# A change to a kernel

A Trainium2 kernel in Tile for eight cores. Each change is traced through the code before it is run; then its result is given, and at the end why.

## The inputs

From the reference program:

~~~python
kernel_name = 'mk_vit_tower_d1_tok_img1024_r4_d8f67f'
~~~

The reference program's inputs, by name, type and shape, before any split over the cores:

~~~text
x: bfloat16 [16, 3, 96, 96]
L0_tok_W: bfloat16 [256, 768]
L0_tok_b: bfloat16 [256]
L0_tok_class_token: bfloat16 [1, 1, 256]
L0_tok_pos_embedding: bfloat16 [1, 37, 256]
L0_attn_w_q: bfloat16 [256, 256]
L0_attn_w_k: bfloat16 [256, 256]
L0_attn_w_v: bfloat16 [256, 256]
L0_attn_w_o: bfloat16 [256, 256]
L0_attn_rel_emb: bfloat16 [65, 16]
L0_ffn_gate_w: bfloat16 [32, 256]
L0_ffn_gate_bias: bfloat16 [32]
L0_ffn_w_gate: bfloat16 [32, 128, 256]
L0_ffn_w_up: bfloat16 [32, 128, 256]
L0_ffn_w_down: bfloat16 [32, 256, 128]
L0_ffn_sh_gate: bfloat16 [256, 256]
L0_ffn_sh_up: bfloat16 [256, 256]
L0_ffn_sh_down: bfloat16 [256, 256]
~~~

## The kernel

This version passes the check below. Lines that stand in the diff are not repeated here, as marked.

~~~python
import numpy as np
import ml_dtypes
from concourse import mybir
import concourse.bass as bass
ALL = ("core_a", "core_b", "hbm")
ACT = mybir.ActivationFunctionType
# ... lines 7 to 12 stand in the diff
T = 74
def input_shard_spec():
    return {
        "x": (ALL, None, None, None),
        "L0_ffn_w_gate": (ALL, None, None),
        "L0_ffn_w_up": (ALL, None, None),
        "L0_ffn_w_down": (ALL, None, None),
    }
def _tables():
    cb = np.zeros((128, 384), np.float32)
    p = np.arange(128)
    cb[:, 0:128] = np.eye(128)
    cb[p, 128 + (p ^ 1)] = 1.0
    cb[p, 256 + p // 16] = 1.0
    t = np.arange(T)
    for j in range(L):
        cb[j, 266 + t] = (t % L == j)
    cb[37, 266 + t] = (t % L >= 1)
    cb[38, 266 + t] = (t % L == 0)
    k = np.arange(L)
    cb[:L, 340:340 + L] = np.where(k[:, None] <= k[None, :], 0.0, -1e30)
    cf = np.zeros((128, 152), np.float32)
    d = p % 16
    inv = (1.0 / np.float32(10000.0) ** (np.arange(0, 16, 2, dtype=np.float32) / 16)).astype(np.float32)
    ang = (t // 2).astype(np.float32)[None, :] * inv[d // 2][:, None]
    cf[:, 0:T] = np.cos(ang)
    cf[:, T:2 * T] = np.sin(ang) * np.where(d % 2 == 0, -1.0, 1.0)[:, None]
    for e in range(2):
        cf[:, 148 + e] = ((p // 16) % 2 == e)
    return cb.astype(ml_dtypes.bfloat16), cf
def kernel(tc, ins, outs):
    nc = tc.nc
    out = outs[0]
    G = [list(range(8))]
# ... lines 47 to 65 stand in the diff
        pb = tile([39, 256], BF, "pb")
# ... lines 67 to 107 stand in the diff
            if ev[0] % 2:
                nc.vector.tensor_copy(out=o, in_=i)
            else:
# ... lines 111 to 384 stand in the diff
            cc.wait_inc(cc.sems[0], inc, acquire=[fin[:]])
        nc.sync.dma_start(out=out.rearrange("(r b) s d -> (b s) r d", b=2), in_=fin[:])
~~~

## The check

Each version is built for the chip and then run in the instruction-level simulator with its race detector on. The run must end, and the outputs must be finite and agree with the reference within bounds. A version can fail by a data race, a semaphore race, a deadlock, NaN or inf, wrong values, a read of memory that it has not written, or a refusal by the build. The simulator fills memory that was never written with NaN and refuses most reads of bytes that still belong to an earlier tile. Tile gives a tile its slot at its first write; tiles of one tag take their slots in the order in which the code first writes them, while other ready work may be reordered; a deadlock over slots is found when the kernel is built. The race detector takes semaphore waits and drains, with what follows from them, as order. Queue order serves between TensorE's matmuls and transposes, except in the row-tile case below; on another engine it does not order a compute instruction's write after an earlier compute instruction's read, whatever the distance. It also counts as data races, when nothing orders them, two engines on one PSUM bank and 32-partition quadrant, reads included; two matmuls from different row tiles of one tiling mode into one bank and quadrant; and two Pool instructions in which different Q7 cores both read or both write the same 16 partitions, the cores being counted from each operand's start partition. A wait on an engine's compute instruction covers its earlier compute instructions. Most reads of SBUF or PSUM bytes last written under another tensor's name are refused, padding included.

## Change 1, to the kernel above

~~~diff
--- before.py
+++ after.py
@@ -7,6 +7,7 @@
 OP = mybir.AluOpType
 AX = mybir.AxisListType
 BF = mybir.dt.bfloat16
+HF = mybir.dt.float16
 F32 = mybir.dt.float32
 RANGES = [(0, 12), (12, 12), (24, 13)]
 L = 37
@@ -47,19 +48,23 @@
     cb_np, cf_np = _tables()
     cb_d = nc.inline_tensor(cb_np)
     cf_d = nc.inline_tensor(cf_np)
-    with tc.sbuf_pool(name="sb", bufs=1) as sb:
+    with tc.sbuf_pool(name="sb", bufs=1) as sb, tc.psum_pool(name="ps", bufs=1) as ps:
         def tile(shape, dt, name):
             return sb.tile(shape, dt, name=name)
-        xr = tile([128, 2, L, 16], BF, "xr")
-        nc.gpsimd.memset(xr[:], 0.0)
+        def bank(tag, bufs=1):
+            return ps.tile([128, 512], F32, name=tag, bufs=bufs)
+        wn = tile([128, 2, 768], BF, "wn")
+        nc.sync.dma_start(out=wn[:], in_=ins["L0_tok_W"].rearrange("(a p) k -> p a k", p=128))
         cb = tile([128, 384], BF, "cb")
         nc.scalar.dma_start(out=cb[:], in_=cb_d[:])
-        wn = tile([128, 2, 768], BF, "wn")
-        nc.sync.dma_start(out=wn[:], in_=ins["L0_tok_W"].rearrange("(a p) k -> p a k", p=128))
+        eps = tile([T, 1], F32, "eps")
+        xr = tile([128, 2, L, 16], BF, "xr")
+        nc.vector.memset(xr[:, :, 0, :], 0.0)
+        nc.vector.memset(xr[32:64, :, 1:L, 0:8].bitcast(F32), 0.0)
         x = ins["x"]
-        for b in range(2):
-            for c in range(3):
-                eng = nc.sync if (3 * b + c) % 2 == 0 else nc.scalar
+        for c in range(3):
+            for b in range(2):
+                eng = nc.sync if b == 0 else nc.scalar
                 eng.dma_start(
                     out=xr[16 * c:16 * c + 16, b, 1:L, :].rearrange("p (g n) w -> p g (n w)", g=6),
                     in_=x[b, c].rearrange("(g p) w -> p g w", p=16))
@@ -67,41 +72,46 @@
         nc.gpsimd.dma_start(out=pb[0:37, :], in_=ins["L0_tok_pos_embedding"][0])
         nc.gpsimd.dma_start(out=pb[37:38, :], in_=ins["L0_tok_b"].rearrange("(a d) -> a d", a=1))
         nc.gpsimd.dma_start(out=pb[38:39, :], in_=ins["L0_tok_class_token"][0])
+        qn = {}
+        for i, w in enumerate("qkvo"):
+            qn[w] = tile([128, 2, 256], BF, "w%sn" % w)
+        for w, eng in zip("qkv", (nc.sync, nc.sync, nc.scalar)):
+            eng.dma_start(out=qn[w][:], in_=ins["L0_attn_w_" + w].rearrange("(a p) k -> p a k", p=128))
+        egn = tile([128, 4, 256], BF, "egn")
+        eun = tile([128, 4, 256], BF, "eun")
+        edn = tile([128, 4, 2, 128], BF, "edn")
+        nc.sync.dma_start(out=egn[:], in_=ins["L0_ffn_w_gate"].rearrange("e i h -> i e h"))
+        nc.sync.dma_start(out=eun[:], in_=ins["L0_ffn_w_up"].rearrange("e i h -> i e h"))
+        nc.sync.dma_start(out=edn[:], in_=ins["L0_ffn_w_down"].rearrange("e (a p) i -> p e a i", p=128))
         relx = tile([73, 16], BF, "relx")
         nc.gpsimd.memset(relx[:], 0.0)
         rel = ins["L0_attn_rel_emb"]
         nc.gpsimd.dma_start(out=relx[0:4, :], in_=rel[0:1, :].to_broadcast([4, 16]))
         nc.gpsimd.dma_start(out=relx[4:69, :], in_=rel[:, :])
-        qn = {}
-        for i, w in enumerate("qkvo"):
-            qn[w] = tile([128, 2, 256], BF, "w%sn" % w)
-            (nc.sync if i % 2 == 0 else nc.scalar).dma_start(
-                out=qn[w][:], in_=ins["L0_attn_w_" + w].rearrange("(a p) k -> p a k", p=128))
         cf = tile([128, 152], F32, "cf")
-        nc.scalar.dma_start(out=cf[:], in_=cf_d[:])
+        nc.gpsimd.dma_start(out=cf[:], in_=cf_d[:])
+        nc.sync.dma_start(out=qn["o"][:], in_=ins["L0_attn_w_o"].rearrange("(a p) k -> p a k", p=128))
         gwn = tile([32, 256], BF, "gwn")
         nc.sync.dma_start(out=gwn[:], in_=ins["L0_ffn_gate_w"][:, :])
         gbias = tile([T, 32], BF, "gbias")
-        nc.scalar.dma_start(out=gbias[:], in_=ins["L0_ffn_gate_bias"].rearrange("(a e) -> a e", a=1).to_broadcast([T, 32]))
-        egn = tile([128, 4, 256], BF, "egn")
-        eun = tile([128, 4, 256], BF, "eun")
-        edn = tile([128, 4, 2, 128], BF, "edn")
-        nc.sync.dma_start(out=egn[:], in_=ins["L0_ffn_w_gate"].rearrange("e i h -> i e h"))
-        nc.scalar.dma_start(out=eun[:], in_=ins["L0_ffn_w_up"].rearrange("e i h -> i e h"))
-        nc.sync.dma_start(out=edn[:], in_=ins["L0_ffn_w_down"].rearrange("e (a p) i -> p e a i", p=128))
+        nc.sync.dma_start(out=gbias[:], in_=ins["L0_ffn_gate_bias"].rearrange("(a e) -> a e", a=1).to_broadcast([T, 32]))
         sgn = tile([128, 2, 256], BF, "sgn")
         sun = tile([128, 2, 256], BF, "sun")
         sdn = tile([128, 2, 256], BF, "sdn")
-        nc.scalar.dma_start(out=sgn[:], in_=ins["L0_ffn_sh_gate"].rearrange("(a p) k -> p a k", p=128))
+        nc.sync.dma_start(out=sgn[:], in_=ins["L0_ffn_sh_gate"].rearrange("(a p) k -> p a k", p=128))
         nc.sync.dma_start(out=sun[:], in_=ins["L0_ffn_sh_up"].rearrange("(a p) k -> p a k", p=128))
-        nc.scalar.dma_start(out=sdn[:], in_=ins["L0_ffn_sh_down"].rearrange("(a p) k -> p a k", p=128))
+        nc.sync.dma_start(out=sdn[:], in_=ins["L0_ffn_sh_down"].rearrange("(a p) k -> p a k", p=128))
+        dummy = tile([1, 2], F32, "dummy")
+        nc.gpsimd.memset(dummy[:], 0.0)
+        nc.scalar.activation(dummy[:, 0:1], dummy[:, 1:2], ACT.Exp)
         ident = cb[:, 0:128]
-        eps = tile([T, 1], F32, "eps")
-        nc.vector.memset(eps[:], 1e-5)
-        ones = tile([37, 32], BF, "ones")
-        nc.vector.memset(ones[:], 1.0)
+        mhalf = tile([T, 1], F32, "mhalf")
+        nc.gpsimd.memset(mhalf[:], -0.5)
+        ones = tile([37, 2], HF, "ones")
+        nc.gpsimd.memset(ones[:], 1.0)
         sbf = tile([37, 1280], BF, "sbf")
         nc.gpsimd.memset(sbf[:, 1184:1280], 0.0)
+        identh = tile([128, 128], HF, "identh")
         ev = [0]
         def evac(o, i):
             ev[0] += 1
@@ -111,274 +121,286 @@
                 nc.scalar.copy(o, i)
         def mm(o, l, r, s, e):
             nc.tensor.matmul(o, lhsT=l, rhs=r, start=s, stop=e, skip_group_check=True)
-        with tc.psum_pool(name="psA", bufs=1) as ps:
-            wT = tile([112, 8, 256], BF, "wT")
-            for b in range(2):
-                nc.vector.tensor_copy(out=xr[64:112, b, :, 0:8], in_=xr[0:48, b, :, 8:16])
-            for jp in range(4):
-                pt = ps.tile([128, 512], F32, name="pt", bufs=3)
-                nc.vector.memset(pt[32:64, :], 0.0)
-                for s in range(2):
-                    for jj in range(2):
-                        for a in range(2):
-                            j = 8 * s + 2 * jp + jj
-                            mm(pt[64 * s:64 * s + 48, jj * 256 + a * 128:jj * 256 + a * 128 + 128], wn[:, a, j::16], ident, jj + a == 0, jj + a == 2)
-                evac(wT[:, 2 * jp:2 * jp + 2, :].rearrange("p a d -> p (a d)"), pt[0:112, :])
-            ph = ps.tile([T, 256], F32, name="ph")
-            mm(ph[:], cb[0:39, 266:340], pb[:], True, False)
-            for j in range(8):
-                mm(ph[:], xr[0:112, :, :, j].rearrange("p b n -> p (b n)"), wT[:, j, :], False, j == 7)
-            h = tile([T, 256], F32, "h")
-            nc.scalar.copy(h[:], ph[:])
-            def layernorm(src, nm):
-                st = tile([T, 6], F32, nm + "st")
-                mv = tile([T, 2], F32, nm + "mv")
-                rs = tile([T, 1], F32, nm + "rs")
-                hn = tile([T, 256], BF, nm + "hn")
-                nc.vector.bn_stats(out=st[:], in_=src)
-                nc.vector.bn_aggr(out=mv[:], in_=st[:])
-                ln = tile([T, 1], F32, nm + "ln")
-                nc.scalar.activation(ln[:], mv[:, 1:2], ACT.Ln, bias=eps[:])
-                nc.scalar.activation(rs[:], ln[:], ACT.Exp, scale=-0.5)
-                nc.vector.tensor_scalar(out=hn[:], in0=src, scalar1=mv[:, 0:1], scalar2=rs[:], op0=OP.subtract, op1=OP.mult)
-                return hn
-            def transposed(hn, nm, pool):
-                pt = pool.tile([128, 512], F32, name="pt", bufs=3)
-                for a in range(2):
-                    mm(pt[:, a * T:(a + 1) * T], hn[:, a * 128:(a + 1) * 128], ident[0:T, 0:T], a == 0, a == 1)
-                hT = tile([128, 2, T], BF, nm)
-                nc.vector.tensor_copy(out=hT[:].rearrange("p a (q b) -> p a b q", b=2), in_=pt[:, 0:2 * T].rearrange("p (a b q) -> p a b q", a=2, b=2))
-                return hT
-            qkT = {}
-            for w in "qk":
-                qkT[w] = tile([128, 2, 2, 2, 128], BF, "w%sT" % w)
+        def layernorm(src, nm):
+            st = tile([T, 6], F32, nm + "st")
+            mv = tile([T, 2], F32, nm + "mv")
+            ve = tile([T, 1], F32, nm + "ve")
+            rs = tile([T, 1], F32, nm + "rs")
+            hn = tile([T, 256], HF, nm + "hn")
+            nc.vector.bn_stats(out=st[:], in_=src)
+            nc.vector.bn_aggr(out=mv[:], in_=st[:])
+            nc.vector.tensor_scalar(out=ve[:], in0=mv[:, 1:2], scalar1=1e-5, scalar2=None, op0=OP.add)
+            nc.gpsimd.tensor_tensor(out=rs[:], in0=ve[:], in1=mhalf[:], op=OP.pow)
+            nc.vector.tensor_scalar(out=hn[:], in0=src, scalar1=mv[:, 0:1], scalar2=rs[:], op0=OP.subtract, op1=OP.mult)
+            return hn
+        wT = tile([112, 8, 256], BF, "wT")
+        pts = []
+        for jp in range(4):
+            pt = bank("pt", 3) if jp < 3 else bank("E")
+            nc.vector.memset(pt[32:64, :], 0.0)
+            pts.append(pt)
+        nc.vector.tensor_copy(out=identh[:], in_=ident)
+        for jp in range(4):
+            pt = pts[jp]
+            for s in range(2):
+                for jj in range(2):
+                    for a in range(2):
+                        j = 8 * s + 2 * jp + jj
+                        mm(pt[64 * s:64 * s + 48, jj * 256 + a * 128:jj * 256 + a * 128 + 128], wn[:, a, j::16], ident, jj + a == 0, jj + a == 2)
+            evac(wT[:, 2 * jp:2 * jp + 2, :].rearrange("p a d -> p (a d)"), pt[0:112, :])
+        for b in range(2):
+            nc.vector.tensor_copy(out=xr[64:112, b, :, 0:8], in_=xr[0:48, b, :, 8:16])
+        phb = bank("A")
+        ph = phb[0:T, 0:256]
+        mm(ph, cb[0:39, 266:340], pb[:], True, False)
+        for j in range(8):
+            mm(ph, xr[0:112, :, :, j].rearrange("p b n -> p (b n)"), wT[:, j, :], False, j == 7)
+        hn = layernorm(ph, "l1")
+        h = tile([T, 256], F32, "h")
+        nc.scalar.copy(h[:], ph)
+        hT = tile([128, 2, T], HF, "hT")
+        pt = bank("A")
+        for a in range(2):
+            mm(pt[:, a * T:(a + 1) * T], hn[:, a * 128:(a + 1) * 128], identh[0:T, 0:T], a == 0, a == 1)
+        nc.vector.tensor_copy(out=hT[:].rearrange("p a (q b) -> p a b q", b=2), in_=pt[:, 0:2 * T].rearrange("p (a b q) -> p a b q", a=2, b=2))
+        qkT = {}
+        for w in "qk":
+            qkT[w] = tile([128, 2, 2, 2, 128], HF, "w%sT" % w)
+            for cc in range(2):
+                pt = bank("pt", 3)
+                for hf in range(2):
+                    mm(pt[:, hf * 256:(hf + 1) * 256], qn[w][:, hf, cc * 128:(cc + 1) * 128], cb[:, 0:256], hf == 0, hf == 1)
+                o = qkT[w][:, cc].rearrange("p a b d -> p (a b d)")
+                if w == "q":
+                    nc.scalar.mul(o, pt[:], 0.25)
+                else:
+                    evac(o, pt[:])
+        wvT = tile([128, 2, 256], HF, "wvT")
+        pt = bank("pt", 3)
+        for cc in range(2):
+            for a in range(2):
+                mm(pt[:, cc * 256 + a * 128:cc * 256 + a * 128 + 128], qn["v"][:, a, cc * 128:(cc + 1) * 128], ident, cc + a == 0, cc + a == 2)
+        evac(wvT[:].rearrange("p a d -> p (a d)"), pt[:])
+        pA, pB, pv = bank("B"), bank("C"), bank("D")
+        for v, pq in enumerate((pA, pB)):
+            for i, (w, hf) in enumerate((("q", 0), ("q", 1), ("k", 0), ("k", 1))):
                 for cc in range(2):
-                    pt = ps.tile([128, 512], F32, name="pt", bufs=3)
-                    for hf in range(2):
-                        mm(pt[:, hf * 256:(hf + 1) * 256], qn[w][:, hf, cc * 128:(cc + 1) * 128], cb[:, 0:256], hf == 0, hf == 1)
-                    o = qkT[w][:, cc].rearrange("p a b d -> p (a b d)")
-                    if w == "q":
-                        nc.scalar.mul(o, pt[:], 0.25)
-                    else:
-                        evac(o, pt[:])
-            wvT = tile([128, 2, 256], BF, "wvT")
-            pt = ps.tile([128, 512], F32, name="pt", bufs=3)
+                    mm(pq[:, i * T:(i + 1) * T], qkT[w][:, cc, hf, v, :], hT[:, cc, :], i + cc == 0, i == 3 and cc == 1)
+        for b in range(2):
             for cc in range(2):
-                for a in range(2):
-                    mm(pt[:, cc * 256 + a * 128:cc * 256 + a * 128 + 128], qn["v"][:, a, cc * 128:(cc + 1) * 128], ident, cc + a == 0, cc + a == 2)
-            evac(wvT[:].rearrange("p a d -> p (a d)"), pt[:])
-            woM = tile([128, 2, 2, 256], BF, "woM")
-            pt = ps.tile([128, 512], F32, name="pt", bufs=3)
-            for hf in range(2):
-                for a in range(2):
-                    mm(pt[:, hf * 256 + a * 128:hf * 256 + a * 128 + 128], qn["o"][:, a, hf * 128:(hf + 1) * 128], ident, hf + a == 0, hf + a == 2)
-            for e in range(2):
-                nc.vector.tensor_scalar(out=woM[:, :, e, :], in0=pt[:].rearrange("p (a d) -> p a d", a=2), scalar1=cf[:, 148 + e:149 + e], scalar2=None, op0=OP.mult)
-            relT = tile([128, 73], BF, "relT")
-            pr = ps.tile([128, 512], F32, name="pt", bufs=3)
-            relx8 = tile([73, 8, 16], BF, "relx8")
-            nc.vector.tensor_copy(out=relx8[:], in_=relx[:, :].unsqueeze(1).to_broadcast([73, 8, 16]))
-            mm(pr[:, 0:73], relx8[:].rearrange("p a d -> p (a d)"), ident[0:73, 0:73], True, True)
-            evac(relT[:], pr[:, 0:73])
-            RT = tile([37, L, 32], BF, "RT")
-            for q0 in range(0, L, 16):
-                n = min(16, L - q0)
-                pr = ps.tile([128, 512], F32, name="pt", bufs=3)
-                for q in range(q0, q0 + n):
-                    mm(pr[0:37, (q - q0) * 32:(q - q0 + 1) * 32], ident[0:73, 36 - q:73 - q], relx[:, :].unsqueeze(1).to_broadcast([73, 2, 16]), q == q0, q == q0 + n - 1)
-                evac(RT[:, q0:q0 + n, :].rearrange("p a d -> p (a d)"), pr[0:37, 0:n * 32])
-            gwT = tile([128, 2, 32], BF, "gwT")
-            pr = ps.tile([128, 512], F32, name="pt", bufs=3)
-            for a in range(2):
-                mm(pr[:, a * 32:(a + 1) * 32], gwn[:, a * 128:(a + 1) * 128], ident[0:32, 0:32], a == 0, a == 1)
-            evac(gwT[:].rearrange("p a d -> p (a d)"), pr[:, 0:64])
-            hn = layernorm(ph[:], "l1")
-            hT = transposed(hn, "hT1", ps)
-            pA = ps.tile([128, 4, T], F32, name="pA")
-            pB = ps.tile([128, 4, T], F32, name="pB")
-            for v, pq in enumerate((pA, pB)):
-                for i, (w, hf) in enumerate((("q", 0), ("q", 1), ("k", 0), ("k", 1))):
-                    for cc in range(2):
-                        mm(pq[:, i, :], qkT[w][:, cc, hf, v, :], hT[:, cc, :], i + cc == 0, i == 3 and cc == 1)
-            pv = ps.tile([37, 2, 256], F32, name="pv")
-            for b in range(2):
-                for cc in range(2):
-                    mm(pv[:, b, :], hT[:, cc, b::2], wvT[:, cc, :], b + cc == 0, b + cc == 2)
-            V = tile([37, 2, 256], BF, "V")
-            nc.scalar.copy(V[:], pv[:])
-            t1 = tile([128, 4, T], F32, "t1")
-            t2 = tile([128, 4, T], F32, "t2")
-            qk = tile([128, 4, T], BF, "qk")
-            nc.vector.tensor_tensor(out=t1[:], in0=pA[:], in1=cf[:, 0:T].unsqueeze(1).to_broadcast([128, 4, T]), op=OP.mult)
-            nc.vector.tensor_tensor(out=t2[:], in0=pB[:], in1=cf[:, T:2 * T].unsqueeze(1).to_broadcast([128, 4, T]), op=OP.mult)
-            nc.vector.tensor_tensor(out=qk[:], in0=t1[:], in1=t2[:], op=OP.add)
-            QBD = tile([128, L, 2, 8, 2], BF, "QBD")
-            for hf in range(2):
-                nc.vector.tensor_tensor(
-                    out=QBD[:, :, hf], in0=qk[:, hf, :].rearrange("p (q b) -> p q b", b=2).unsqueeze(2).to_broadcast([128, L, 8, 2]),
-                    in1=cb[:, 256:264].unsqueeze(1).unsqueeze(3).to_broadcast([128, L, 8, 2]), op=OP.mult)
-        with tc.psum_pool(name="psB", bufs=1) as ps:
-            S = []
-            for r, (q0, n) in enumerate(RANGES):
-                s = ps.tile([37, 13, 32], F32, name="S%d" % r)
-                S.append(s)
-                mm(s[:, 0:n, :], ident[0:37, 0:37], cb[0:37, 340 + q0:340 + q0 + n].unsqueeze(2).to_broadcast([37, n, 32]), True, False)
-            for r, (q0, n) in enumerate(RANGES):
-                for q in range(q0, q0 + n):
-                    mm(S[r][:, q - q0, :], relT[:, 36 - q:73 - q], QBD[:, q].rearrange("p a c b -> p (a c b)"), False, False)
-                for b in range(2):
-                    for hf in range(2):
-                        mm(S[r][:, 0:n, :].rearrange("p q (a c b) -> p q a c b", a=2, b=2)[:, :, hf, :, b],
-                           qk[:, 2 + hf, b::2], QBD[:, q0:q0 + n, hf, :, b], False, False)
-                o = sbf[:, q0 * 32:(q0 + n) * 32]
-                i = S[r][:, 0:n, :].rearrange("p q c -> p (q c)")
-                if r == 1:
-                    nc.scalar.copy(o, i)
-                else:
-                    nc.vector.tensor_copy(out=o, in_=i)
-            tt = ps.tile([128, 10, 38], BF, name="tt")
-            for c in range(10):
-                nc.tensor.transpose(tt[:, c, 0:37], sbf[:, c * 128:(c + 1) * 128], ident[0:37, 0:37])
-            negm = tile([128, 10], BF, "negm")
-            nc.vector.tensor_reduce(out=negm[:], in_=tt[:, :, 0:37], axis=AX.X, op=OP.max, negate=True)
-            AT = tile([37, L, 32], BF, "AT")
-            for r, (q0, n) in enumerate(RANGES):
-                for c in range(q0 // 4, (q0 + n + 3) // 4):
-                    m = min(4, L - 4 * c)
-                    mm(S[r][:, 4 * c - q0:4 * c - q0 + m, :].rearrange("p q c -> p (q c)"),
-                       negm[:, c:c + 1].to_broadcast([128, 37]), ident[:, 0:32 * m], False, 4 * c + m == q0 + n)
-                nc.scalar.activation(AT[:, q0:q0 + n, :], S[r][:, 0:n, :], ACT.Exp)
-            dummy = tile([1, 1], F32, "dummy")
-            nc.scalar.activation(dummy[:], AT[0:1, L - 1, 0:1], ACT.Silu)
-            pc = ps.tile([128, L, 8], F32, name="pc")
-            pn = ps.tile([128, L, 8], F32, name="pn")
-            ATv = AT[:].rearrange("k q (a c) -> k q a c", a=2)
-            for q in range(L):
-                for g in range(4):
-                    mm(pc[32 * g:32 * g + 32, q, :].rearrange("p (a c) -> p a c", a=2), RT[:, q, :], ATv[:, q, :, 4 * g:4 * g + 4], q == 0, False)
-            for g in range(4):
-                mm(pn[32 * g:32 * g + 32, :, :].rearrange("p q (a c) -> p q a c", a=2), ones[:], ATv[:, :, :, 4 * g:4 * g + 4], True, True)
-            for b in range(2):
-                for hf in range(2):
-                    for g in range(4):
-                        mm(pc[32 * g:32 * g + 32, :, :].rearrange("p q (a e b) -> p q a e b", a=2, b=2)[:, :, hf, :, b],
-                           V[:, b, hf * 128 + 32 * g: hf * 128 + 32 * g + 32],
-                           AT[:].rearrange("k q (a g e b) -> k q a g e b", a=2, g=4, b=2)[:, :, hf, g, :, b], False, b == 1 and hf == 1)
-            rinv = tile([128, L, 8], F32, "rinv")
-            nc.vector.reciprocal(out=rinv[:], in_=pn[:])
-            cn = tile([128, 4, 2, L], BF, "cn")
-            nc.vector.tensor_tensor(out=cn[:].rearrange("p c b q -> p q c b"), in0=pc[:].rearrange("p q (c b) -> p q c b", b=2),
-                                    in1=rinv[:].rearrange("p q (c b) -> p q c b", b=2), op=OP.mult)
-            po = ps.tile([T, 256], F32, name="po")
-            for hf in range(2):
-                for e in range(2):
-                    mm(po[:], cn[:, 2 * hf + e].rearrange("p b q -> p (b q)"), woM[:, hf, e, :], hf + e == 0, hf + e == 2)
-            h2 = tile([T, 256], F32, "h2")
-            nc.vector.tensor_tensor(out=h2[:], in0=po[:], in1=h[:], op=OP.add)
-        pay = tile([128, 4, 768], BF, "pay")
-        shg = tile([128, 2, 256], BF, "shg")
-        shu = tile([128, 2, 256], BF, "shu")
-        shd = tile([128, 2, 256], BF, "shd")
-        recv = [tile([128, 8, 768], BF, "recv%d" % j) for j in range(4)]
-        with tc.psum_pool(name="psW", bufs=1) as ps:
-            for e in range(4):
-                pt = ps.tile([128, 768], F32, name="pw", bufs=1)
-                for hc in range(2):
-                    mm(pt[:, hc * 128:hc * 128 + 128], egn[:, e, hc * 128:hc * 128 + 128], ident, hc == 0, False)
-                    mm(pt[:, 256 + hc * 128:256 + hc * 128 + 128], eun[:, e, hc * 128:hc * 128 + 128], ident, False, hc == 1)
-                for hc in range(2):
-                    mm(pt[:, 512 + hc * 128:512 + hc * 128 + 128], edn[:, e, hc, :], ident, hc == 0, hc == 1)
-                evac(pay[:, e, 0:512], pt[:, 0:512])
-                evac(pay[:, e, 512:768], pt[:, 512:768])
-            for src, dst in ((sgn, shg), (sun, shu), (sdn, shd)):
-                pt = ps.tile([128, 512], F32, name="pw2", bufs=1)
-                for cc in range(2):
-                    for a in range(2):
-                        mm(pt[:, cc * 256 + a * 128:cc * 256 + a * 128 + 128], src[:, a, cc * 128:(cc + 1) * 128], ident, cc + a == 0, cc + a == 2)
-                evac(dst[:].rearrange("p a d -> p (a d)"), pt[:])
+                mm(pv[0:37, b * 256:(b + 1) * 256], hT[:, cc, b::2], wvT[:, cc, :], b + cc == 0, b + cc == 2)
+        t1 = tile([128, 4, T], F32, "t1")
+        t2 = tile([128, 4, T], F32, "t2")
+        qk = tile([128, 4, T], HF, "qk")
+        pAv = pA[:, 0:4 * T].rearrange("p (i t) -> p i t", i=4)
+        pBv = pB[:, 0:4 * T].rearrange("p (i t) -> p i t", i=4)
+        nc.vector.tensor_tensor(out=t1[:], in0=pAv, in1=cf[:, 0:T].unsqueeze(1).to_broadcast([128, 4, T]), op=OP.mult)
+        nc.vector.tensor_tensor(out=t2[:], in0=pBv, in1=cf[:, T:2 * T].unsqueeze(1).to_broadcast([128, 4, T]), op=OP.mult)
+        nc.vector.tensor_tensor(out=qk[:], in0=t1[:], in1=t2[:], op=OP.add)
+        QBD = tile([128, L, 2, 8, 2], HF, "QBD")
+        for hf in range(2):
+            nc.vector.tensor_tensor(
+                out=QBD[:, :, hf], in0=qk[:, hf, :].rearrange("p (q b) -> p q b", b=2).unsqueeze(2).to_broadcast([128, L, 8, 2]),
+                in1=cb[:, 256:264].unsqueeze(1).unsqueeze(3).to_broadcast([128, L, 8, 2]), op=OP.mult)
+        V = tile([37, 2, 256], HF, "V")
+        nc.scalar.copy(V[:].rearrange("p b d -> p (b d)"), pv[0:37, :])
+        relT = tile([128, 73], HF, "relT")
+        pr = bank("pt", 3)
+        relx8 = tile([73, 8, 16], BF, "relx8")
+        nc.gpsimd.tensor_copy(out=relx8[:], in_=relx[:, :].unsqueeze(1).to_broadcast([73, 8, 16]))
+        mm(pr[:, 0:73], relx8[:].rearrange("p a d -> p (a d)"), ident[0:73, 0:73], True, True)
+        evac(relT[:], pr[:, 0:73])
+        pay = tile([128, 4, 768], HF, "pay")
+        recv = [tile([128, 8, 768], HF, "recv%d" % j) for j in range(4)]
+        for e in range(4):
+            pt = bank("pt", 3)
+            for hc in range(2):
+                mm(pt[:, hc * 128:hc * 128 + 128], egn[:, e, hc * 128:hc * 128 + 128], ident, hc == 0, False)
+                mm(pt[:, 256 + hc * 128:256 + hc * 128 + 128], eun[:, e, hc * 128:hc * 128 + 128], ident, False, hc == 1)
+            nc.vector.tensor_copy(out=pay[:, e, 0:512], in_=pt[:])
+            pt = bank("pt", 3)
+            for hc in range(2):
+                mm(pt[:, hc * 128:hc * 128 + 128], edn[:, e, hc, :], ident, hc == 0, hc == 1)
+            nc.scalar.copy(pay[:, e, 512:768], pt[:, 0:256])
         with tc.collective(replica_groups=G, shared_outs=[r[:] for r in recv], sems=4) as cc:
             incs = []
             for j in range(4):
                 incs.append(cc.remote_dma_broadcast_einops(recv[j][:], pay[:, j, :], remote_sem=cc.sems[j], repeat="R p f -> S p R f"))
             for j in range(4):
                 cc.wait_inc(cc.sems[j], incs[j], acquire=[recv[j][:]])
-        with tc.psum_pool(name="psC", bufs=1) as ps:
-            hn2 = layernorm(h2[:], "l2")
-            pt = ps.tile([128, 2, T], F32, name="small", bufs=1)
+        S = []
+        for r, (q0, n) in enumerate(RANGES):
+            s = bank("BCD"[r])[0:37, 0:n * 32].rearrange("p (q c) -> p q c", c=32)
+            S.append(s)
+            mm(s, ident[0:37, 0:37], cb[0:37, 340 + q0:340 + q0 + n].unsqueeze(2).to_broadcast([37, n, 32]), True, False)
+            for q in range(q0, q0 + n):
+                mm(s[:, q - q0, :], relT[:, 36 - q:73 - q], QBD[:, q].rearrange("p a c b -> p (a c b)"), False, False)
+            for b in range(2):
+                for hf in range(2):
+                    mm(s.rearrange("p q (a c b) -> p q a c b", a=2, b=2)[:, :, hf, :, b],
+                       qk[:, 2 + hf, b::2], QBD[:, q0:q0 + n, hf, :, b], False, False)
+            o = sbf[:, q0 * 32:(q0 + n) * 32]
+            i = s.rearrange("p q c -> p (q c)")
+            if r == 1:
+                nc.scalar.copy(o, i)
+            else:
+                nc.vector.tensor_copy(out=o, in_=i)
+        tt = bank("A")
+        negm = tile([128, 10], BF, "negm")
+        AT = tile([37, 40, 32], HF, "AT")
+        nc.gpsimd.memset(AT[:, 37:40, :], 0.0)
+        for r, (q0, n) in enumerate(RANGES):
+            c0, c1 = q0 // 4, (q0 + n + 3) // 4
+            for c in range(c0, c1):
+                mm(tt[:, c * 37:(c + 1) * 37], sbf[:, c * 128:(c + 1) * 128], ident[0:37, 0:37], c == 0, False)
+            nc.vector.tensor_reduce(out=negm[:, c0:c1], in_=tt[:, c0 * 37:c1 * 37].rearrange("p (c k) -> p c k", k=37), axis=AX.X, op=OP.max, negate=True)
+            for c in range(c0, c1):
+                m = min(4, L - 4 * c)
+                mm(S[r][:, 4 * c - q0:4 * c - q0 + m, :].rearrange("p q c -> p (q c)"),
+                   negm[:, c:c + 1].to_broadcast([128, 37]), ident[:, 0:32 * m], False, 4 * c + m == q0 + n)
+            nc.scalar.activation(AT[:, q0:q0 + n, :], S[r], ACT.Exp)
+        nc.scalar.activation(dummy[:, 0:1], AT[0:1, L - 1, 0:1], ACT.Silu)
+        RT = tile([37, L, 32], HF, "RT")
+        for q0 in range(0, L, 16):
+            n = min(16, L - q0)
+            pr = bank("pt", 3)
+            for q in range(q0, q0 + n):
+                mm(pr[0:37, (q - q0) * 32:(q - q0 + 1) * 32], ident[0:73, 36 - q:73 - q], relx[:, :].unsqueeze(1).to_broadcast([73, 2, 16]), q == q0, q == q0 + n - 1)
+            evac(RT[:, q0:q0 + n, :].rearrange("p a d -> p (a d)"), pr[0:37, 0:n * 32])
+        woM = tile([128, 2, 2, 256], HF, "woM")
+        pt = bank("pt", 3)
+        for hf in range(2):
             for a in range(2):
-                mm(pt[:, a, :], hn2[:, a * 128:(a + 1) * 128], ident[0:T, 0:T], a == 0, a == 1)
-            hT2 = tile([128, 2, T], BF, "hT2")
-            nc.vector.tensor_copy(out=hT2[:], in_=pt[:])
-            pl = ps.tile([128, 2, T], F32, name="small", bufs=1)
-            plv = pl[0:T, 0, 0:32]
+                mm(pt[:, hf * 256 + a * 128:hf * 256 + a * 128 + 128], qn["o"][:, a, hf * 128:(hf + 1) * 128], ident, hf + a == 0, hf + a == 2)
+        for e in range(2):
+            nc.vector.tensor_scalar(out=woM[:, :, e, :], in0=pt[:].rearrange("p (a d) -> p a d", a=2), scalar1=cf[:, 148 + e:149 + e], scalar2=None, op0=OP.mult)
+        pc = bank("E")[:, 0:L * 8].rearrange("p (q c) -> p q c", c=8)
+        pn = bank("pt", 3)[:, 0:320].rearrange("p (q c) -> p q c", c=8)
+        psum_s = bank("pt", 3)
+        ATv = AT[:].rearrange("k q (a c) -> k q a c", a=2)
+        for c in range(10):
+            mm(psum_s[:, c:c + 1], AT[:, 4 * c:4 * c + 4, :].rearrange("k q c -> k (q c)"), ones[:, 0:1], c == 0, c == 9)
+        rinv = tile([128, 10], F32, "rinv")
+        rinvh = tile([128, 10], HF, "rinvh")
+        nc.vector.tensor_scalar(out=rinv[:], in0=psum_s[:, 0:10], scalar1=1e-6, scalar2=None, op0=OP.max)
+        with nc.allow_low_precision("softmax denominators lie in [1, 37]"):
+            nc.vector.reciprocal(out=rinvh[:], in_=rinv[:])
+        for q in range(L):
+            for g in range(4):
+                mm(pc[32 * g:32 * g + 32, q, :].rearrange("p (a c) -> p a c", a=2), RT[:, q, :], ATv[:, q, :, 4 * g:4 * g + 4], q == 0, False)
+        for b in range(2):
+            for hf in range(2):
+                for g in range(4):
+                    mm(pc[32 * g:32 * g + 32, :, :].rearrange("p q (a e b) -> p q a e b", a=2, b=2)[:, :, hf, :, b],
+                       V[:, b, hf * 128 + 32 * g: hf * 128 + 32 * g + 32],
+                       AT[:, 0:L].rearrange("k q (a g e b) -> k q a g e b", a=2, g=4, b=2)[:, :, hf, g, :, b], False, b == 1 and hf == 1)
+        idv = identh[:].rearrange("p (q a c) -> p q a c", q=4, a=2)
+        for c in range(10):
+            for g in range(4):
+                mm(pn[32 * g:32 * g + 32, 4 * c:4 * c + 4, :].rearrange("p q (a c) -> p q a c", a=2),
+                   rinvh[:, c:c + 1].to_broadcast([128, 32]), idv[:, :, :, 4 * g:4 * g + 4], c == 0, c == 9)
+        pns = tile([128, L, 8], F32, "pns")
+        nc.scalar.copy(pns[:], pn[:, 0:L, :])
+        cn = tile([128, 4, 2, L], HF, "cn")
+        nc.vector.tensor_tensor(out=cn[:].rearrange("p c b q -> p q c b"), in0=pc.rearrange("p q (c b) -> p q c b", b=2),
+                                in1=pns[:].rearrange("p q (c b) -> p q c b", b=2), op=OP.mult)
+        po = bank("A")[0:T, 0:256]
+        for hf in range(2):
+            for e in range(2):
+                mm(po, cn[:, 2 * hf + e].rearrange("p b q -> p (b q)"), woM[:, hf, e, :], hf + e == 0, hf + e == 2)
+        h2 = tile([T, 256], F32, "h2")
+        nc.vector.tensor_tensor(out=h2[:], in0=po, in1=h[:], op=OP.add)
+        hn2 = layernorm(h2[:], "l2")
+        pt = bank("A")
+        for a in range(2):
+            mm(pt[:, a * T:(a + 1) * T], hn2[:, a * 128:(a + 1) * 128], identh[0:T, 0:T], a == 0, a == 1)
+        hT2 = tile([128, 2, T], HF, "hT2")
+        nc.vector.tensor_copy(out=hT2[:].rearrange("p a t -> p (a t)"), in_=pt[:, 0:2 * T])
+        gwT = tile([128, 2, 32], HF, "gwT")
+        pr = bank("pt", 3)
+        for a in range(2):
+            mm(pr[:, a * 32:(a + 1) * 32], gwn[:, a * 128:(a + 1) * 128], ident[0:32, 0:32], a == 0, a == 1)
+        evac(gwT[:].rearrange("p a d -> p (a d)"), pr[:, 0:64])
+        shg = tile([128, 2, 256], HF, "shg")
+        shu = tile([128, 2, 256], HF, "shu")
+        shd = tile([128, 2, 256], HF, "shd")
+        for src, dst in ((sgn, shg), (sun, shu), (sdn, shd)):
+            pt = bank("pt", 3)
             for cc in range(2):
-                mm(plv, hT2[:, cc, :], gwT[:, cc, :], cc == 0, cc == 1)
-            sc0 = tile([T, 32], F32, "sc0")
-            nc.scalar.activation(sc0[:], plv, ACT.Tanh, scale=0.5)
-            sc = tile([T, 32], F32, "sc")
-            nc.vector.tensor_scalar(out=sc[:], in0=sc0[:], scalar1=0.5, scalar2=0.5, op0=OP.mult, op1=OP.add)
-            scb = tile([T, 8, 4], F32, "scb")
-            scbf = scb[:].rearrange("t g e -> t (g e)")
-            nc.vector.tensor_tensor(out=scbf, in0=sc[:], in1=gbias[:], op=OP.add)
-            pr = tile([T, 8, 6], F32, "pr")
-            nc.vector.tensor_tensor(out=pr[:, :, 0:3], in0=scb[:, :, 0:3], in1=scb[:, :, 1:4], op=OP.add)
-            nc.vector.tensor_tensor(out=pr[:, :, 3:5], in0=scb[:, :, 0:2], in1=scb[:, :, 2:4], op=OP.add)
-            nc.vector.tensor_tensor(out=pr[:, :, 5:6], in0=scb[:, :, 0:1], in1=scb[:, :, 3:4], op=OP.add)
-            gs = tile([T, 8], F32, "gs")
-            nc.vector.tensor_reduce(out=gs[:], in_=pr[:], axis=AX.X, op=OP.max)
-            g8 = tile([T, 8], F32, "g8")
-            nc.vector.max(out=g8[:], in_=gs[:])
-            nc.vector.memset(g8[:, 4:8], 3.0e38)
-            gr = tile([T, 8], F32, "gr")
-            nc.vector.match_replace(out=gr[:], in_to_replace=g8[:], in_values=gs[:], imm_value=-1.0e30)
-            msk = tile([T, 8, 4], F32, "msk")
-            mskf = msk[:].rearrange("t g e -> t (g e)")
-            nc.vector.scalar_tensor_tensor(out=msk[:], in0=gr[:].unsqueeze(2).to_broadcast([T, 8, 4]), scalar=-1.0e30, in1=scb[:], op0=OP.is_equal, op1=OP.mult)
-            m8 = tile([T, 8], F32, "m8")
-            nc.vector.max(out=m8[:], in_=mskf)
-            mr = tile([T, 32], F32, "mr")
-            nc.vector.match_replace(out=mr[:], in_to_replace=m8[:], in_values=mskf, imm_value=-1.0e30)
-            wsel = tile([T, 32], F32, "wsel")
-            wsum = tile([T, 1], F32, "wsum")
-            nc.vector.scalar_tensor_tensor(out=wsel[:], in0=mr[:], scalar=-1.0e30, in1=sc[:], op0=OP.is_equal, op1=OP.mult, accum_out=wsum[:])
-            wr = tile([T, 1], F32, "wr")
-            nc.vector.tensor_scalar(out=wr[:], in0=wsum[:], scalar1=1e-20, scalar2=None, op0=OP.add)
-            nc.vector.reciprocal(out=wr[:], in_=wr[:])
-            comb = tile([T, 32], BF, "comb")
-            nc.vector.tensor_scalar(out=comb[:], in0=wsel[:], scalar1=wr[:], scalar2=2.5, op0=OP.mult, op1=OP.mult)
-            py = ps.tile([T, 256], F32, name="py")
-            def unit(u):
-                if u < 2:
-                    return ([shg[:, cc, u * 128:(u + 1) * 128] for cc in range(2)], [shu[:, cc, u * 128:(u + 1) * 128] for cc in range(2)], shd[:, u, :], None)
-                j, R = divmod(u - 2, 8)
-                w = recv[j]
-                return ([w[:, R, cc * 128:cc * 128 + 128] for cc in range(2)], [w[:, R, 256 + cc * 128:384 + cc * 128] for cc in range(2)], w[:, R, 512:768], 4 * R + j)
-            groups = [(0, 2)] + [(2 + 4 * i, 4) for i in range(8)]
-            for u0, n in groups:
-                pg = ps.tile([128, 4, T], F32, name="pg", bufs=2)
-                pu = ps.tile([128, 4, T], F32, name="pu", bufs=2)
-                us = [unit(u) for u in range(u0, u0 + n)]
+                for a in range(2):
+                    mm(pt[:, cc * 256 + a * 128:cc * 256 + a * 128 + 128], src[:, a, cc * 128:(cc + 1) * 128], ident, cc + a == 0, cc + a == 2)
+            evac(dst[:].rearrange("p a d -> p (a d)"), pt[:])
+        plv = bank("pt", 3)[0:T, 0:32]
+        for cc in range(2):
+            mm(plv, hT2[:, cc, :], gwT[:, cc, :], cc == 0, cc == 1)
+        sc0 = tile([T, 32], F32, "sc0")
+        nc.scalar.activation(sc0[:], plv, ACT.Tanh, scale=0.5)
+        sc = tile([T, 32], F32, "sc")
+        nc.vector.tensor_scalar(out=sc[:], in0=sc0[:], scalar1=0.5, scalar2=0.5, op0=OP.mult, op1=OP.add)
+        scb = tile([T, 8, 4], F32, "scb")
+        scbf = scb[:].rearrange("t g e -> t (g e)")
+        nc.vector.tensor_tensor(out=scbf, in0=sc[:], in1=gbias[:], op=OP.add)
+        pr = tile([T, 8, 6], F32, "pr")
+        nc.vector.tensor_tensor(out=pr[:, :, 0:3], in0=scb[:, :, 0:3], in1=scb[:, :, 1:4], op=OP.add)
+        nc.vector.tensor_tensor(out=pr[:, :, 3:5], in0=scb[:, :, 0:2], in1=scb[:, :, 2:4], op=OP.add)
+        nc.vector.tensor_tensor(out=pr[:, :, 5:6], in0=scb[:, :, 0:1], in1=scb[:, :, 3:4], op=OP.add)
+        gs = tile([T, 8], F32, "gs")
+        nc.vector.tensor_reduce(out=gs[:], in_=pr[:], axis=AX.X, op=OP.max)
+        g8 = tile([T, 8], F32, "g8")
+        nc.vector.max(out=g8[:], in_=gs[:])
+        nc.vector.memset(g8[:, 4:8], 3.0e38)
+        gr = tile([T, 8], F32, "gr")
+        nc.vector.match_replace(out=gr[:], in_to_replace=g8[:], in_values=gs[:], imm_value=-1.0e30)
+        msk = tile([T, 8, 4], F32, "msk")
+        mskf = msk[:].rearrange("t g e -> t (g e)")
+        nc.vector.scalar_tensor_tensor(out=msk[:], in0=gr[:].unsqueeze(2).to_broadcast([T, 8, 4]), scalar=-1.0e30, in1=scb[:], op0=OP.is_equal, op1=OP.mult)
+        m8 = tile([T, 8], F32, "m8")
+        nc.vector.max(out=m8[:], in_=mskf)
+        mr = tile([T, 32], F32, "mr")
+        nc.vector.match_replace(out=mr[:], in_to_replace=m8[:], in_values=mskf, imm_value=-1.0e30)
+        wsel = tile([T, 32], F32, "wsel")
+        wsum = tile([T, 1], F32, "wsum")
+        nc.vector.scalar_tensor_tensor(out=wsel[:], in0=mr[:], scalar=-1.0e30, in1=sc[:], op0=OP.is_equal, op1=OP.mult, accum_out=wsum[:])
+        wr = tile([T, 1], F32, "wr")
+        nc.vector.tensor_scalar(out=wr[:], in0=wsum[:], scalar1=1e-20, scalar2=None, op0=OP.add)
+        nc.vector.reciprocal(out=wr[:], in_=wr[:])
+        comb = tile([T, 32], HF, "comb")
+        nc.vector.tensor_scalar(out=comb[:], in0=wsel[:], scalar1=wr[:], scalar2=2.5, op0=OP.mult, op1=OP.mult)
+        py = bank("A")[0:T, 0:256]
+        def unit(u):
+            if u < 2:
+                return ([shg[:, cc, u * 128:(u + 1) * 128] for cc in range(2)], [shu[:, cc, u * 128:(u + 1) * 128] for cc in range(2)], shd[:, u, :], None)
+            j, R = divmod(u - 2, 8)
+            w = recv[j]
+            return ([w[:, R, cc * 128:cc * 128 + 128] for cc in range(2)], [w[:, R, 256 + cc * 128:384 + cc * 128] for cc in range(2)], w[:, R, 512:768], 4 * R + j)
+        groups = [(0, 2)] + [(2 + 4 * i, 4) for i in range(8)]
+        for gi, (u0, n) in enumerate(groups):
+            pg = bank("BC"[gi % 2])
+            pu = bank("DE"[gi % 2])
+            us = [unit(u) for u in range(u0, u0 + n)]
+            for i, (wg, wu, wd, e) in enumerate(us):
+                for cc in range(2):
+                    mm(pg[:, i * T:(i + 1) * T], wg[cc], hT2[:, cc, :], i + cc == 0, i == n - 1 and cc == 1)
+            for i, (wg, wu, wd, e) in enumerate(us):
+                for cc in range(2):
+                    mm(pu[:, i * T:(i + 1) * T], wu[cc], hT2[:, cc, :], i + cc == 0, i == n - 1 and cc == 1)
+            sg = sb.tile([128, 4 * T], HF, name="sg", bufs=3)
+            nc.scalar.activation(sg[:, 0:n * T], pg[:, 0:n * T], ACT.Silu)
+            a = sb.tile([128, 4 * T], HF, name="act", bufs=9)
+            nc.vector.tensor_tensor(out=a[:, 0:n * T], in0=sg[:, 0:n * T], in1=pu[:, 0:n * T], op=OP.mult)
+            if us[0][3] is not None:
+                pcb = bank("pt", 3)
                 for i, (wg, wu, wd, e) in enumerate(us):
-                    for cc in range(2):
-                        mm(pg[:, i, :], wg[cc], hT2[:, cc, :], i + cc == 0, i == n - 1 and cc == 1)
-                for i, (wg, wu, wd, e) in enumerate(us):
-                    for cc in range(2):
-                        mm(pu[:, i, :], wu[cc], hT2[:, cc, :], i + cc == 0, i == n - 1 and cc == 1)
-                sg = sb.tile([128, 4, T], BF, name="sg", bufs=3)
-                nc.scalar.activation(sg[:, 0:n, :], pg[:, 0:n, :], ACT.Silu)
-                a = sb.tile([128, 4, T], BF, name="act", bufs=3)
-                nc.vector.tensor_tensor(out=a[:, 0:n, :], in0=sg[:, 0:n, :], in1=pu[:, 0:n, :], op=OP.mult)
-                if us[0][3] is not None:
-                    pcb = ps.tile([128, 4, T], F32, name="pcb", bufs=2)
-                    for i, (wg, wu, wd, e) in enumerate(us):
-                        mm(pcb[:, i, :], comb[:, e:e + 1].to_broadcast([T, 128]), ident[0:T, 0:T], i == 0, i == n - 1)
-                    a2 = sb.tile([128, 4, T], BF, name="act2", bufs=3)
-                    nc.vector.tensor_tensor(out=a2[:], in0=a[:], in1=pcb[:], op=OP.mult)
-                    a = a2
-                for i, (wg, wu, wd, e) in enumerate(us):
-                    mm(py[:], a[:, i, :], wd, u0 + i == 0, u0 + i == 33)
-            y = tile([T, 256], BF, "y")
-            nc.vector.tensor_tensor(out=y[:], in0=py[:], in1=h2[:], op=OP.add)
+                    mm(pcb[:, i * T:(i + 1) * T], comb[:, e:e + 1].to_broadcast([T, 128]), identh[0:T, 0:T], i == 0, i == n - 1)
+                cs = sb.tile([128, 4 * T], HF, name="cs", bufs=3)
+                nc.scalar.copy(cs[:], pcb[:, 0:4 * T])
+                a2 = sb.tile([128, 4 * T], HF, name="act2", bufs=3)
+                nc.vector.tensor_tensor(out=a2[:], in0=a[:], in1=cs[:], op=OP.mult)
+                a = a2
+            for i, (wg, wu, wd, e) in enumerate(us):
+                mm(py, a[:, i * T:(i + 1) * T], wd, u0 + i == 0, u0 + i == 33)
+        y = tile([T, 256], BF, "y")
+        nc.vector.tensor_tensor(out=y[:], in0=py, in1=h2[:], op=OP.add)
         fin = tile([T, 8, 256], BF, "fin")
         with tc.collective(replica_groups=G, shared_outs=[fin[:]], sems=1) as cc:
             inc = cc.remote_dma_broadcast_einops(fin[:], y[:], remote_sem=cc.sems[0], repeat="R p f -> S p R f")
~~~

### Trace

Step 1. The diff by hunk.
- Hunk 1 adds `HF`, which is float16.
- Hunk 2 opens one PSUM pool with tags pt (3 buffers), A, B, C, D and E. It replaces the full memset of `xr` by two smaller ones and moves loads between queues.
- Hunk 3 reorders the weight loads. It adds `dummy`, `mhalf`, `ones` [37, 2] and `identh`, and leaves `eps` with no writer.
- Hunk 4 flattens four PSUM pools into the `bank` tags and turns most operands into fp16. Layernorm uses Pool `pow`. The payload broadcast moves earlier. The max transposes run per range. `AT` is padded to 40 queries, and the denominators go through `psum_s`, `rinv`, `rinvh` and `pn`. The FFN uses banks B to E, `cs` and `act` with 9 buffers.

Step 2. Is every byte of `xr` that is read also written? The readers are `xr[0:112, :, :, j]` for j 0 to 7 and the copies `xr[64:112, b, :, 0:8]` from `xr[0:48, b, :, 8:16]`. The DMAs fill partitions 0-15, 16-31 and 32-47, token columns 1 to 36, all 16 pixels. Column 0 is zeroed on all 128 partitions. Partitions 48-63, columns 1 to 36, pixels 0-7 come from `xr[32:64, :, 1:L, 0:8].bitcast(F32)`, where eight bf16 values make four aligned words. Partitions 64-111 come from the copies. The union covers 0-111, and the c = 2 DMA follows the memset under tracked dependencies on the same tile.

Step 3. PSUM space: 3 + 5 = 8 banks of 2 KiB, the whole buffer. Can the slots deadlock? Tag A runs `phb`, the hn transpose, `tt`, `po`, the hn2 transpose, `py`. The `phb` readers are layernorm and the copy to `h`, and neither needs a later A tile. B, C and D hold `pA`, `pB`, `pv` and then the three S tiles; the earlier readers are `t1`, `t2` and `V`. E holds `pts[3]`, then `pc`, then `pu` on odd groups; `cn` frees `pc`. On pt, `pn` is requested before `psum_s`, but `psum_s` is written first, and its last read, into `rinv`, comes before the first write of `pn`, so three slots serve. Every release rests on work written earlier.

Step 4. The first transposes: `nc.vector.memset(pt[32:64, :], 0.0)` precedes the matmuls into 0-47 and 64-111, and the evacuation reads 0-111. Rows 48-63 are the zeros, so nothing stale is read. Column halves jj 0 and 1 fill 512 fp32, and `start` falls once per s on the first matmul, in separate quadrants.

Step 5. Layernorm: `ve` is variance plus 1e-5, and `mhalf` is memset before `op=OP.pow`. All operands are [74, 1] in SBUF, legal as to memory for Pool. The Trainium skill does not say which ALU ops Pool takes. `eps` is neither written nor read.

Step 6. Matmul operand pairs. `hn` meets `identh`, `qkT` meets `hT`, `relT` and `qk` meet `QBD`, `RT` and `V` meet `AT`, `cn` meets `woM`, and `comb` meets `identh`: fp16 with fp16. The mask, `negm` and `sbf` matmuls stay bf16 with bf16. In particular -1e30 stays in bf16 and fp32, where it is finite; no masked score passes through fp16 before Exp turns it into 0.

Step 7. `tt` holds ten chunks of 37 columns, 370 of 512. Only c = 0 starts, which the PSUM page of the Trainium skill says clears the bits of the whole bank on the written quadrants; later chunks overwrite on clear bits. M is 128, so all four quadrants are covered. For range 0, c is 0-2; range 1, 3-5; range 2, 6-9. Chunk 9 reads the `sbf` columns 1152-1279, of which 1184-1279 were zeroed. The reduces read a bank that the next range writes, and the dependency tracker orders accesses within one bank.

Step 8. The denominators. `AT` is [37, 40, 32]; Exp writes queries 0-36 and `nc.gpsimd.memset(AT[:, 37:40, :], 0.0)` writes 37-39. `psum_s[:, c]` sums over keys for 128 (query, head) rows, four queries per c.
- c = 0: queries 0-3, every sum near 1 to 37.
- c = 5: queries 20-23, likewise.
- c = 9: queries 36-39. Rows 0-31 are query 36; rows 32-127 are the padding and sum to exactly 0.
Then `scalar1=1e-6 ... op=OP.max` puts 1e-6 in `rinv[32:128, 9]`. Its division by zero is avoided in fp32.

Step 9. What does the next line store? `nc.vector.reciprocal(out=rinvh[:], in_=rinv[:])` has an fp16 output. 1 / 1e-6 is 1e6, while the largest finite fp16 is 65504. Under an ordinary IEEE conversion, rows 32-127 of `rinvh[:, 9]` become inf. The statement `softmax denominators lie in [1, 37]` holds for real queries only, and `allow_low_precision` is no clamp. The Trainium skill does not say whether this conversion saturates; no printed line bounds the value.

Step 10. Do the padding rows stay apart from used results? The `pn` matmul takes `rinvh[:, c:c + 1].to_broadcast([128, 32])` against `idv[:, :, :, 4 * g:4 * g + 4]`, contracting over all 128 rows. For c = 9, g = 0, the output column of query 36, a = 0, head 0 is rinvh[0]·1 plus rinvh[p]·0 for every other p. The rows 32-127 contribute inf·0, which is NaN. So `pn[:, 36, :]`, a real query, is NaN, not only the padded columns 37-39. `pns` copies `pn[:, 0:L, :]`, `cn` multiplies it, and `po` carries NaN into tokens with q = 36 of both images, then into `h2` and the output. It depends on no schedule and no input.

Step 11. Remaining places. `pc` starts at q = 0 on each quadrant and its last matmuls accumulate over set bits. `pn` starts at c = 0 on each quadrant; 40 · 8 = 320 columns fit one bank. All `pc` matmuls contract 37 rows from partition 0, one row tile, and `pn` has its own bank.

Step 12. The collective: `pay` is filled for four experts before the broadcast, and each `wait_inc` acquires its `recv[j]` on its own semaphore. FFN group 0 has n = 2 and reads only 2·T columns. Group 4 uses B and D with four units; group 8, the last, ends at u = 33, the stop condition. `cs` takes `pcb[:, 0:4 * T]`, all four written since routed groups have n = 4. Nothing here fails.

Step 13. Weighing. The fp16 overflow in `rinvh` is met on every schedule, and its inf times the zeros of the identity becomes NaN in a real query. The doubt left is a saturating conversion, which would give 65504·0 = 0 and correct values, and to a lesser degree Pool `pow` at the build. The forecast is NaN or inf.

Verdict before the run: it produces NaN or inf (chance of passing: 24 in 100).

### Result

The version produced NaN or inf.

~~~text
concourse.bass_interp.WorkerFailure: Worker process crashed during simulation: 1 (exit code 1), 2 (exit code 1), 3 (exit code 1), 4 (exit code 1), 5 (exit code 1), 6 (exit code 1), 7 (exit code 1), 8 (exit code 1)
Worker 1 raised bass_rust.NonfiniteError: the PE array's copy of I-714's weights has 3072 nonfinite elements, 75%
(The other workers' errors are in this exception's `raised`, and on stderr.)
~~~

## Trying a fix

Steps 9 and 10 found this. The 3072 nonfinite elements are rows 32-127 of `rinvh[:, 9]`, 96 rows broadcast to 32 columns; of 128 × 32 weights that is 75%. The repair needs a floor whose reciprocal is finite in fp16, yet far below every real denominator.

~~~diff
--- before.py
+++ after.py
@@ -283,5 +283,5 @@
         rinv = tile([128, 10], F32, "rinv")
         rinvh = tile([128, 10], HF, "rinvh")
-        nc.vector.tensor_scalar(out=rinv[:], in0=psum_s[:, 0:10], scalar1=1e-6, scalar2=None, op0=OP.max)
+        nc.vector.tensor_scalar(out=rinv[:], in0=psum_s[:, 0:10], scalar1=1e-3, scalar2=None, op0=OP.max)
         with nc.allow_low_precision("softmax denominators lie in [1, 37]"):
             nc.vector.reciprocal(out=rinvh[:], in_=rinv[:])
~~~

With the floor at 1e-3 the padding rows store about 1000 in `rinvh`, and 1000 times the zeros of `identh` is 0, so query 36 keeps its own reciprocal. Real sums stay near 1 or above and are not touched. No tile, bank or dependency changes. The risk left is what the stop hid: fp16 accuracy in the FFN, the bank rotation there and the late waits. The version should pass. Chance of passing: 84 in 100.

The patched version passed the check.

The run confirms that a floor of 1e-3 ends the nonfinite weights and that nothing behind them fails; the patched version was not run on a chip. The patch cures the fault: the padding rows now store about 1000, a finite fp16 value. It gives up no overlap and no part of the change. The other printed reciprocal, of `wr`, is F32 and needs no mending.

## Why change 1 failed

The deciding rule is arithmetic in the code: a floor under an fp32 value guards its reciprocal only if the floor's inverse also fits the dtype that stores it, here fp16 with 65504 as its largest finite value.

The kernel before the change took the reciprocal in fp32, of 37 real queries only, with no padding.

On a chip harm follows too, if fp16 overflow gives inf: inf times the zeros of `idv` is NaN, and it reaches `pn[:, 36, :]`, a real query that `pns` copies. No chip run shows it.

The trace in hindsight. Steps 8 to 10 decided it, and they hold.

Step 9 left open a saturating conversion; the message settles it for the simulator, not for a chip. Step 5 left open whether Pool takes `op=OP.pow`; the patched version keeps that line, so the build accepts it. Step 10 names only tokens with q = 36; the hn2 transpose with `identh` would, by the same inf or NaN times zero rule, carry NaN to the other tokens of `hT2` (not run).

To carry over. When a reciprocal's output becomes fp16 and its input includes padded entries, check that the floor's inverse stays below 65504, and whether a matmul that contracts over those entries multiplies them by zero into a used column.
